# A change to a kernel

A Trainium2 kernel in raw Bass. Each change is traced through the code before it is run; then its result is given, and at the end why.

## The inputs

From the reference program:

~~~python
kernel_name = 'mk_cond_seq_d2_seqx_r4_6b415d'
~~~

The reference program's inputs, by name, type and shape:

~~~text
x: float32 [32, 64, 256]
cond_256: float32 [32, 64]
L0_cond_norm_w: float32 [256, 64]
L0_cond_up_w: float32 [2048, 256]
L0_cond_down_w: float32 [256, 1024]
L1_cond_Wd: float32 [128, 256]
L1_cond_bd: float32 [128]
L1_cond_Wu: float32 [256, 128]
L1_cond_bu: float32 [256]
L1_cond_Wdd: float32 [32768, 64]
L1_cond_bdd: float32 [32768]
L1_cond_Wdu: float32 [32768, 64]
L1_cond_bdu: float32 [32768]
~~~

## The kernel

This version passes the check below. Parts that the changes do not touch are left out, as marked.

~~~python
import concourse.bass as bass
from concourse import mybir
from contextlib import ExitStack
def build_program(nc, x, cond, norm_w, up_w, down_w, Wd, bd, Wu, bu, Wdd, bdd, Wdu, bdu, out):
    fp32, fp32r, bf16, i32 = mybir.dt.float32, mybir.dt.float32r, mybir.dt.bfloat16, mybir.dt.int32
    ALU, ACT, AX = mybir.AluOpType, mybir.ActivationFunctionType, mybir.AxisListType
    P = 128
    B, L, D = x.shape
    H = cond.shape[1]
    F = down_w.shape[1]
    N = Wd.shape[0]
    T = B * L // P
    BT = P // L
    KD = D // P
    KF = F // P
    FC = 512
    CH = F // FC
    G = P // 32
    HH = H // 32
    ND = N // T
    NU = D // T
    EPS, DELTA_SCALE, QMAX = 1e-6, 0.1, 127.0
    ROUND = 1.5 * 2.0 ** 23
    assert (P, B, L, D, H, F, N) == (128, 32, 64, 256, 64, 1024, 128)
    x_rows = x.rearrange("(t a) l d -> (a l) t d", a=BT)
# ... lines 26 to 29 left out
    with ctx:
        def sb(name, shape, dt=fp32):
            return ctx.enter_context(nc.sbuf_tensor(name, shape, dt))
        def pb(name, shape, dt=fp32):
            return ctx.enter_context(nc.psum_tensor(name, shape, dt))
        def sem(name):
            return ctx.enter_context(nc.semaphore(name))
        ident = sb("ident", [P, P])
        ident16 = sb("ident16", [P, P], bf16)
# ... lines 39 to 42 left out
        upT_hi = sb("upT_hi", [P, KD, 2 * F], fp32r)
        upT_lo = sb("upT_lo", [P, KD, 2 * F], fp32r)
        wqT = sb("wqT", [P, KF, D], bf16)
        WdT = sb("WdT", [P, KD, B, N])
        WuT = sb("WuT", [P, B, D])
        base_d = sb("base_d", [P, KD, N])
        base_u = sb("base_u", [P, D])
# ... lines 50 to 58 left out
        norm_sb = sb("norm_sb", [P, KD, H])
# ... lines 60 to 74 left out
        hid = sb("hid", [P, F])
        hidr = sb("hidr", [P, F])
        q16 = [sb(f"q16_{u}", [P, F], bf16) for u in range(2)]
# ... lines 78 to 85 left out
        down_nat = sb("down_nat", [P, KD, F])
        down16 = sb("down16", [P, KD, F], bf16)
        junk = sb("junk", [P, D], bf16)
        wd_nat = hid[:, 0:D]
        bdd_nat = hid[:, D:2 * D]
        wu_nat = hid[:, 2 * D:3 * D].rearrange("p (k n) -> p k n", n=N)
        bdu_nat = hid[:, 3 * D:4 * D].rearrange("p (k n) -> p k n", n=N)
        up_nat = x1T[:, :].rearrange("p (k d) -> p k d", d=D)
        val_ps = [pb(f"val_ps{c}", [P, FC]) for c in range(CH)]
        gate_ps = [pb(f"gate_ps{c}", [P, FC]) for c in range(CH)]
        q_ps = pb("q_ps", [P, KF, P], bf16)
        y_ps = pb("y_ps", [P, 512])
        t_ps = pb("t_ps", [P, 512])
        gen_ps = pb("gen_ps", [P, 512])
        scale_ps = y_ps[:, 384:384 + KD * B].rearrange("p (k b) -> p k b", b=B)
        wqT_ps = y_ps[:, :].bitcast(bf16).rearrange("p (k m) -> p k m", m=P)
        up_T_ps = [val_ps[0], val_ps[1], gate_ps[0], gate_ps[1]]
        dn_ps = [val_ps[0], gate_ps[0]]
        up_ps = [val_ps[1], gate_ps[1]]
        dnT_ps = gen_ps
        s_cond_in = sem("s_cond_in")
        s_bias_in = sem("s_bias_in")
        s_base_in = sem("s_base_in")
        s_x_in = [sem("s_x_in0"), sem("s_x_in1")]
        s_up_in = [sem(f"s_up_in{k}") for k in range(2)]
        s_down_in = sem("s_down_in")
# ... lines 112 to 119 left out
        s_scale = sem("s_scale")
# ... lines 121 to 123 left out
        s_upT_ps = sem("s_upT_ps")
        s_upT_hi = sem("s_upT_hi")
        s_upT_lo = sem("s_upT_lo")
        s_wabs = sem("s_wabs")
        s_wsum = sem("s_wsum")
        s_wscale = sem("s_wscale")
        s_wsteps = sem("s_wsteps")
        s_down16 = sem("s_down16")
        s_wqT_ps = sem("s_wqT_ps")
        s_wqT = sem("s_wqT")
        s_base = sem("s_base")
        s_baseT_ps = sem("s_baseT_ps")
        s_baseT = sem("s_baseT")
        s_cdiag = sem("s_cdiag")
        s_xr = sem("s_xr")
        s_xT_ps = sem("s_xT_ps")
        s_hT32 = sem("s_hT32")
# ... lines 141 to 149 left out
        s_hidr = sem("s_hidr")
        s_q = sem("s_q")
        s_qT_ps = sem("s_qT_ps")
        s_qT = sem("s_qT")
# ... lines 154 to 160 left out
        s_gd_ps = sem("s_gd_ps")
        s_gu_ps = sem("s_gu_ps")
        s_gd = sem("s_gd")
        s_gu = sem("s_gu")
# ... lines 165 to 171 left out
        UPG = 4
        UPN = 2 * F // P * KD // UPG
        XA = 4
        PRE = 2
        LAG = 3
        block = ctx.enter_context(nc.Block())
        def early(t, n):
            return isinstance(t, int) and t < n
        def over_tiles(engine, tile):
            for t in range(2):
                tile(t, t)
            with engine.Fori(2, T - 3, 2) as i:
                for u in range(2):
                    tile(i + u, u)
            for t in range(T - 2, T):
                tile(t, t % 2)
        def has_chunk(t):
            return not (isinstance(t, int) and t + PRE >= T)
        @block.sync
        def _(sp):
            def load_d(c, u):
                if not early(c, 2):
                    sp.wait_ge(s_tr_d, c - 1)
                sp.dma_start(nat_d[:, u, :].rearrange("p (q m) -> p q m", q=ND // G),
                             wdd_v[c]).then_inc(s_wdd_in[u], 16)
            def load_u(c, u):
                if not early(c, 2):
                    sp.wait_ge(s_tr_u, c - 1)
                sp.dma_start(nat_u[:, u, :].rearrange("p (q m) -> p q m", q=NU // G),
                             wdu_v[c]).then_inc(s_wdu_in[u], 16)
            x_v = x_sb[:, :].rearrange("p (t d) -> p t d", d=D)
            up_v = up_w.rearrange("(k p) d -> p k d", p=P)
            half = F // P
            load_d(0, 0)
            sp.dma_start(wd_nat[:, :], Wd).then_inc(s_base_in, 16)
            sp.dma_start(bdd_nat[:, :], bdd.rearrange("(n d) -> n d", d=D)).then_inc(s_base_in, 16)
            sp.dma_start(wu_nat[:, :, :], Wu.rearrange("(k p) n -> p k n", p=P)).then_inc(s_base_in, 16)
            sp.dma_start(bdu_nat[:, :, :], bdu.rearrange("(k p n) -> p k n", p=P, n=N)).then_inc(s_base_in, 16)
            sp.dma_start(x_v[:, 0:XA, :], x_rows[:, 0:XA, :]).then_inc(s_x_in[0], 16)
            load_u(0, 0)
            for k in range(2):
                sp.dma_start(up_nat[:, half * k:half * k + half, :],
                             up_v[:, half * k:half * k + half, :]).then_inc(s_up_in[k], 16)
            load_d(1, 1)
            load_u(1, 1)
            sp.dma_start(down_nat[:, :, :], down_w.rearrange("(k p) f -> p k f", p=P)).then_inc(s_down_in, 16)
            sp.dma_start(x_v[:, XA:T, :], x_rows[:, XA:T, :]).then_inc(s_x_in[1], 16)
            sp.dma_start(bd_sb[:, :], bd[:, None]).then_inc(s_bias_in, 16)
            sp.dma_start(bu_sb[:, :], bu[None, :].to_broadcast((P, D))).then_inc(s_bias_in, 16)
            with sp.Fori(2, T - 1, 2) as i:
                for u in range(2):
# ... lines 223 to 229 left out
        def _(pool):
# ... lines 231 to 248 left out
            def tile(t, u):
                if not (isinstance(t, int) and t + 2 >= T):
                    normalise(t + 2, u)
                if not early(t, 2):
                    add_bu(t - 2, u)
                if early(t, 1):
                    pool.wait_ge(s_wscale, 1)
                    nc.gpsimd.tensor_scalar(down_nat[:, :, :], down_nat[:, :, :], wscale[:, :], ROUND,
                                            ALU.mult, ALU.add).then_inc(s_wsteps, 1)
            for t in range(2):
                normalise(t, t)
            over_tiles(pool, tile)
            for t in range(T - 2, T):
                add_bu(t, t % 2)
        @block.scalar
        def _(act):
            for g in range(G):
                act.dma_start(cond4[32 * g:32 * g + 32, :], cond).then_inc(s_cond_in, 16)
            act.dma_start(norm_sb[:, :, :], norm_w.rearrange("(k p) h -> p k h", p=P)).then_inc(s_cond_in, 16)
            def square_sums(first, last):
                for t in range(first, last):
                    if t:
                        act.wait_ge(s_sumsq, t)
                    nc.scalar.activation(junk[:, :], x_sb[:, t * D:t * D + D], ACT.Square,
                                         accum_out=sumsq[:, t:t + 1]).then_inc(s_sumsq, 1)
            def hT_high(t, u):
                act.wait_ge(s_hT32, t + 1)
                if not early(t, 2):
                    act.wait_ge(s_u, CH * (t - 1))
                nc.scalar.activation(hT_hi[u][:, :, :], hT32[:, :, :], ACT.Copy).then_inc(s_hT_hi, 1)
            def gelu(t, c):
                act.wait_ge(s_u, CH * t + c + 1)
                if not early(t, 1):
                    act.wait_ge(s_hid, CH * (t - 1) + c + 1)
                nc.scalar.activation(gel[:, c, :], gate_ps[c][:, :], ACT.Gelu).then_inc(s_gel, 1)
            def copy_qT(t, u):
                act.wait_ge(s_qT_ps, t + 1)
                if not early(t, 2):
                    act.wait_ge(s_y, t - 1)
                nc.scalar.activation(qT[u][:, :, :], q_ps[:, :, :], ACT.Copy).then_inc(s_qT, 1)
            def copy_x1T(t):
                act.wait_ge(s_x1T_ps, t + 1)
                nc.scalar.activation(x1T[:, bass.ds(t * KD * P, KD * P)], t_ps[:, 0:KD * P],
                                     ACT.Copy).then_inc(s_x1T, 1)
            def quantise(t):
                act.wait_ge(s_istep, t + 1)
                if not early(t, 1):
                    act.wait_ge(s_q, t)
                nc.scalar.activation(hidr[:, :], hid[:, :], ACT.Copy, scale=istep[:, :],
                                     bias=ROUND).then_inc(s_hidr, 1)
            def tile(t, u):
                gelu(t, 0)
                if not early(t, 2):
                    copy_x1T(t - 2)
                if not early(t, 1):
                    copy_qT(t - 1, 1 - u)
                if not (isinstance(t, int) and t + 1 == T):
                    hT_high(t + 1, 1 - u)
                if early(t, 1):
                    act.wait_ge(s_down_in, 16)
                    nc.scalar.activation(down16[:, :, :], down_nat[:, :, :], ACT.Abs,
                                         accum_out=wabs[:, :]).then_inc(s_wabs, 1)
                    act.wait_ge(s_x_in[1], 16)
                    square_sums(XA, XA + 2)
                elif early(t, 2):
                    for k in range(KD):
                        act.wait_ge(s_wqT_ps, k + 1)
                        nc.scalar.activation(wqT[:, :, k * P:(k + 1) * P], wqT_ps[:, :, :],
                                             ACT.Copy).then_inc(s_wqT, 1)
                gelu(t, 1)
                if not (isinstance(t, int) and t + 1 == T):
                    quantise(t)
                if early(t, 1):
                    square_sums(XA + 2, XA + 6)
                elif early(t, 2):
                    square_sums(XA + 6, T)
            act.wait_ge(s_cn_T, 1)
            nc.scalar.activation(cT[:, :], y_ps[0:H, 0:B], ACT.Copy)
            nc.scalar.activation(normT[:, :], y_ps[0:H, P:P + D], ACT.Copy).then_inc(s_cn_sb, 1)
            act.wait_ge(s_baseT_ps, 1)
            nc.scalar.activation(base_d[:, :, :].rearrange("p k n -> p (k n)"), t_ps[:, 0:KD * N], ACT.Copy)
            nc.scalar.activation(base_u[:, :], t_ps[:, KD * N:KD * N + D], ACT.Copy).then_inc(s_baseT, 1)
            act.wait_ge(s_scale_ps, 1)
            nc.scalar.activation(scaleT[:, :, :], scale_ps, ACT.Copy, bias=1.0).then_inc(s_scale, 1)
            act.wait_ge(s_x_in[0], 16)
            square_sums(0, XA)
            for k in range(UPN):
                act.wait_ge(s_upT_ps, k + 1)
                kd, blk = k % KD, k // KD * UPG
                nc.scalar.activation(upT_hi[:, kd, blk * P:(blk + UPG) * P], up_T_ps[k % 4][:, :],
                                     ACT.Copy).then_inc(s_upT_hi, 1)
                if k == UPN // 2:
                    hT_high(0, 0)
            over_tiles(act, tile)
            def copy_dn(t, u):
                act.wait_ge(s_dn_ps, t + 1)
                if not early(t, 2):
                    act.wait_ge(s_dnT_ps, t - 1)
                nc.scalar.activation(dnc[u][:, :], dn_ps[u][:, 0:N], ACT.Copy).then_inc(s_dnc, 1)
            def relu(t, u):
                act.wait_ge(s_dnT_ps, t + 1)
                if not early(t, 2):
                    act.wait_ge(s_up_ps, t - 1)
                nc.scalar.activation(dn[u][:, :], dnT_ps[:, 0:P], ACT.Relu, bias=bd_sb[:, :]).then_inc(s_dn, 1)
            act.wait_ge(s_bias_in, 16 * 2)
            head = LAG + 3
            for t in range(head):
                copy_dn(t, t % 2)
                if t:
                    relu(t - 1, 1 - t % 2)
                if t == 1:
                    copy_x1T(T - 2)
                    quantise(T - 1)
                if t == LAG:
                    copy_qT(T - 1, 1)
                if t == LAG + 2:
# ... lines 365 to 371 left out
        def _(dve):
            chain = [0]
            def link(ins):
                chain[0] += 1
                ins.then_inc(s_dve, 1)
                dve.wait_ge(s_dve, chain[0])
# ... lines 378 to 401 left out
            def hT_low(t, u):
                dve.wait_ge(s_hT_hi, t + 1)
                if not early(t, 2):
                    dve.wait_ge(s_u, CH * (t - 1))
                nc.vector.tensor_tensor(hT_lo[u][:, :, :], hT32[:, :, :], hT_hi[u][:, :, :].bitcast(fp32),
                                        ALU.subtract).then_inc(s_hT_lo, 1)
            def transpose_d(c, u, loads):
                dve.wait_ge(s_wdd_in[u], 16 * loads)
                if not early(c, 1):
                    dve.wait_ge(s_gd_ps, c)
                for k in range(HH):
                    src = nat_d[:, u, :].rearrange("p (q r k h) -> p k q r h", k=HH, h=32, q=ND // G)
                    dst = tr_d[:, k, :, :].rearrange("p q (l r) -> p q r l", l=32)
                    last = nc.vector.transpose(dst, src[:, k])
                last.then_inc(s_tr_d, 1)
# ... lines 417 to 425 left out
            def weights_d(c):
                dve.wait_ge(s_gd_ps, c + 1)
                nc.vector.tensor_tensor(
                    WdT[:, :, :, bass.ds(c * ND, ND)].rearrange("p k b n -> p k n b"),
                    gen_ps[:, :].rearrange("p (k n b) -> p k n b", k=KD, b=B),
                    base_d[:, :, bass.ds(c * ND, ND)].unsqueeze(3).to_broadcast((P, KD, ND, B)),
                    ALU.add).then_inc(s_gd, 1)
            def weights_u(c):
                dve.wait_ge(s_gu_ps, c + 1)
                nc.vector.tensor_tensor(
                    WuT[:, :, bass.ds(c * NU, NU)].rearrange("p b d -> p d b"),
                    gen_ps[:, :].rearrange("p (d b) -> p d b", b=B),
                    base_u[:, bass.ds(c * NU, NU)].unsqueeze(2).to_broadcast((P, NU, B)),
                    ALU.add).then_inc(s_gu, 1)
            def hidden(t, c):
                dve.wait_ge(s_gel, CH * t + c + 1)
                if c == 0 and not early(t, 1):
                    dve.wait_ge(s_hidr, t)
                nc.vector.tensor_tensor(hid[:, c * FC:c * FC + FC], val_ps[c][:, :], gel[:, c, :],
                                        ALU.mult).then_inc(s_hid, 1)
            def residual(t, u):
                nc.vector.tensor_tensor(ystep[u][:, :], step[u][:, :], wmean[:, :], ALU.mult).then_inc(s_ystep, 1)
                dve.wait_ge(s_ystep, t + 1)
                dve.wait_ge(s_y, t + 1)
                if not early(t, 2):
                    dve.wait_ge(s_x1T_ps, t - 1)
                    dve.wait_ge(s_x1b, t - 1)
                nc.vector.scalar_tensor_tensor(x1[u][:, :], y_ps[:, 0:D], ystep[u][:, :],
                                               x_sb[:, bass.ds(t * D, D)], ALU.mult, ALU.add).then_inc(s_x1, 1)
            def low_part(k):
                kd, blk = k % KD, k // KD * UPG
                dve.wait_ge(s_upT_hi, k + 1)
                nc.vector.tensor_tensor(upT_lo[:, kd, blk * P:(blk + UPG) * P], up_T_ps[k % 4][:, :],
                                        upT_hi[:, kd, blk * P:(blk + UPG) * P].bitcast(fp32),
                                        ALU.subtract).then_inc(s_upT_lo, 1)
            dve.wait_ge(s_cond_in, 16 * 5)
            link(nc.vector.transpose(cond4T[:, :, :], cond4[:, :].rearrange("p (k h) -> p k h", h=32)))
            dve.wait_ge(s_cdiag, 1)
            for g in range(G):
                q = slice(32 * g, 32 * g + 32)
                nc.vector.tensor_scalar(cdiag[q, :, g, :], cond4T[q, :, :], DELTA_SCALE, None,
                                        ALU.mult).then_inc(s_cdiag, 1)
            transpose_d(0, 0, 1)
            dve.wait_ge(s_base_in, 64)
            nc.vector.scalar_tensor_tensor(wd_nat, bdd_nat, DELTA_SCALE, wd_nat, ALU.mult, ALU.add)
            nc.vector.scalar_tensor_tensor(wu_nat, bdu_nat, DELTA_SCALE, wu_nat, ALU.mult, ALU.add).then_inc(s_base, 1)
            transpose_u(0, 0, 1)
            dve.wait_ge(s_sumsq, XA)
            rms_of(0, XA)
            dve.wait_ge(s_baseT, 1)
            weights_d(0)
            weights_u(0)
            for k in range(UPN // 2):
                low_part(k)
            transpose_d(1, 1, 1)
            dve.wait_ge(s_scale, 1)
            hT_scale(0)
            low_part(UPN // 2)
            transpose_u(1, 1, 1)
            hT_low(0, 0)
            for k in range(UPN // 2 + 1, UPN):
                low_part(k)
            weights_d(1)
            transpose_d(2, 0, 2)
            def tile(t, u, loads):
                hidden(t, 0)
                if early(t, 1):
                    weights_u(1)
                    transpose_u(2, 0, 2)
                if has_chunk(t):
                    weights_d(t + PRE)
                if not (isinstance(t, int) and t + 1 == T):
                    hT_scale(t + 1)
                if not (isinstance(t, int) and t + 1 == T):
                    hT_low(t + 1, 1 - u)
                if loads is not None:
                    transpose_d(t + PRE + 1, 1 - u, loads)
                hidden(t, 1)
                if not early(t, 1):
                    residual(t - 1, 1 - u)
                dve.wait_ge(s_hid, CH * (t + 1))
                nc.vector.tensor_reduce(amax[:, :], hid[:, :], AX.X, ALU.max,
                                        apply_absolute_value=True).then_inc(s_amax, 1)
# ... lines 509 to 513 left out
                if early(t, 1):
                    dve.wait_ge(s_wsum, 1)
                    link(nc.vector.tensor_scalar(wmean[:, :], y_ps[:, 0:1], 1.0 / (D * F), 1e-5, ALU.mult, ALU.max))
                    nc.vector.reciprocal(wscale[:, :], wmean[:, :]).then_inc(s_wscale, 1)
                if has_chunk(t):
                    weights_u(t + PRE)
                dve.wait_ge(s_hidr, t + 1)
                if not early(t, 2):
                    dve.wait_ge(s_qT_ps, t - 1)
                nc.vector.tensor_scalar(q16[u][:, :], hidr[:, :], -ROUND, QMAX, ALU.add,
                                        ALU.min).then_inc(s_q, 1)
                if loads is not None:
                    transpose_u(t + PRE + 1, 1 - u, loads)
                if early(t, 1):
                    dve.wait_ge(s_wsteps, 1)
                    link(nc.vector.tensor_scalar(down_nat[:, :, :], down_nat[:, :, :], ROUND - 1.0, ROUND + 1.0,
                                                 ALU.max, ALU.min))
                    nc.vector.tensor_scalar(down16[:, :, :], down_nat[:, :, :], -ROUND, None,
                                            ALU.add).then_inc(s_down16, 1)
                elif early(t, 2):
                    dve.wait_ge(s_sumsq, T)
                    rms_of(XA, T)
            for t in range(2):
                tile(t, t, (t + PRE + 1) // 2 + 1)
            with dve.Fori(2, T - 5, 2) as i:
                for u in range(2):
                    tile(i + u, u, (i + u + PRE + 1) // 2 + 1)
            for t in range(T - 4, T):
                tile(t, t % 2, (t + PRE + 1) // 2 + 1 if t + PRE + 1 < T else None)
            def finish(t, u):
                dve.wait_ge(s_up_ps, t + 1)
                dve.wait_ge(s_x1b, t + 1)
                nc.vector.tensor_tensor(x1b[:, bass.ds(t * D, D)], up_ps[u][:, 0:D], x1b[:, bass.ds(t * D, D)],
                                        ALU.add).then_inc(s_fin, 1)
            for t in range(LAG):
                finish(t, t % 2)
            residual(T - 1, 1)
            finish(LAG, LAG % 2)
            with dve.Fori(LAG + 1, T - 1, 2) as i:
                for u in range(2):
                    finish(i + u, u)
        @block.tensor
        def _(pe):
            pe.wait_ge(s_ident, 2)
            pe.wait_ge(s_cond_in, 16 * 5)
            nc.tensor.transpose(y_ps[0:H, 0:B], cond4[0:B, :], ident[0:B, 0:B])
            for k in range(KD):
                last = nc.tensor.transpose(y_ps[0:H, P + k * P:2 * P + k * P], norm_sb[:, k, :], ident[:, :])
# ... lines 562 to 564 left out
                last = nc.tensor.matmul(scale_ps[:, k, :], normT[:, k * P:k * P + P], cT[:, :],
                                        start=True, stop=True)
            last.then_inc(s_scale_ps, 1)
            pe.wait_ge(s_base, 1)
            for k in range(KD):
                nc.tensor.transpose(t_ps[:, k * N:k * N + N], wd_nat[:, k * P:k * P + P], ident[:, :])
            for k in range(KD):
                last = nc.tensor.transpose(t_ps[:, KD * N + k * P:KD * N + k * P + P], wu_nat[:, k, :], ident[:, :])
            last.then_inc(s_baseT_ps, 1)
            pe.wait_ge(s_cdiag, 1 + G)
            def transpose_up(k):
                kd, blk = k % KD, k // KD * UPG
                pe.wait_ge(s_up_in[blk // (F // P)], 16)
                if k >= 4:
                    pe.wait_ge(s_upT_lo, k - 3)
                for j in range(UPG):
                    last = nc.tensor.transpose(up_T_ps[k % 4][:, j * P:j * P + P],
                                               up_nat[:, blk + j, kd * P:kd * P + P], ident[:, :])
                last.then_inc(s_upT_ps, 1)
            def transpose_x(t, u):
                pe.wait_ge(s_xr, t + 1)
                if early(t, 1):
                    pe.wait_ge(s_baseT, 1)
                else:
                    pe.wait_ge(s_hT32, t)
                if not early(t, 3):
                    pe.wait_ge(s_x1T, t - 2)
                for k in range(KD):
                    last = nc.tensor.transpose(t_ps[:, k * P:k * P + P], xr[u][:, k * P:k * P + P], ident[:, :])
                last.then_inc(s_xT_ps, 1)
            def up(t, u, c):
                if early(t, 1):
                    pe.wait_ge(s_upT_lo, UPN)
                else:
                    pe.wait_ge(s_hid, CH * (t - 1) + c + 1)
                if c == 0:
                    pe.wait_ge(s_hT_lo, t + 1)
# ... lines 602 to 607 left out
                last.then_inc(s_u, 1)
            def transpose_q(t, u):
                pe.wait_ge(s_q, t + 1)
                if not early(t, 1):
                    pe.wait_ge(s_qT, t)
                for k in range(KF):
                    last = nc.tensor.transpose(q_ps[:, k, :], q16[u][:, k * P:k * P + P], ident16[:, :])
                last.then_inc(s_qT_ps, 1)
            def transpose_w(k):
                pe.wait_ge(s_down16, 1)
                if k:
                    pe.wait_ge(s_wqT, k)
                for f in range(KF):
                    last = nc.tensor.transpose(wqT_ps[:, f, :], down16[:, k, f * P:f * P + P], ident16[:, :])
                last.then_inc(s_wqT_ps, 1)
            def down(t, u):
                pe.wait_ge(s_qT, t + 1)
                if early(t, 1):
                    pe.wait_ge(s_wqT, KD)
# ... lines 627 to 653 left out
            def transpose_x1(t, u, after_x):
                pe.wait_ge(s_x1, t + 1)
                pe.wait_ge(s_hT32, after_x)
                if not early(t, 1):
                    pe.wait_ge(s_x1T, t)
                for k in range(KD):
                    last = nc.tensor.transpose(t_ps[:, k * P:k * P + P], x1[u][:, k * P:k * P + P], ident[:, :])
                last.then_inc(s_x1T_ps, 1)
            generate_d(0)
            generate_u(0)
            for k in range(UPN // 2):
                transpose_up(k)
            transpose_x(0, 0)
            for k in range(UPN // 2, UPN):
                transpose_up(k)
            generate_d(1)
            def tile(t, u):
                up(t, u, 0)
                if early(t, 1):
                    generate_u(1)
                if not early(t, 2):
                    transpose_x1(t - 2, u, t + 1)
                if not early(t, 1):
                    transpose_q(t - 1, 1 - u)
                    if early(t, 2):
                        transpose_w(0)
                if has_chunk(t):
                    generate_d(t + PRE)
                if not (isinstance(t, int) and t + 1 == T):
                    transpose_x(t + 1, 1 - u)
                if early(t, 2) and not early(t, 1):
                    transpose_w(1)
                up(t, u, 1)
                if early(t, 1):
                    pe.wait_ge(s_scale, 1)
                    pe.wait_ge(s_wabs, 1)
                    nc.tensor.matmul(y_ps[:, 0:1], ones[:, :], wabs[:, :], start=True, stop=True).then_inc(s_wsum, 1)
                else:
                    down(t - 1, 1 - u)
                if has_chunk(t):
                    generate_u(t + PRE)
            over_tiles(pe, tile)
            def l1_down(t):
                pe.wait_ge(s_x1T, t + 1)
# ... lines 698 to 707 left out
            def l1_transpose(t):
                pe.wait_ge(s_dnc, t + 1)
                if t:
                    pe.wait_ge(s_dn, t)
                nc.tensor.transpose(dnT_ps[:, 0:P], dnc[t % 2][:, :], ident[:, :]).then_inc(s_dnT_ps, 1)
            def l1_up(t):
                pe.wait_ge(s_dn, t + 1)
                if t >= 2:
# ... lines 716 to 720 left out
                                            WuT[:, t * BT + a, :], start=True, stop=True)
                last.then_inc(s_up_ps, 1)
            pe.wait_ge(s_gd, T)
            pe.wait_ge(s_gu, T)
            for t in range(T + 2):
                if t < T:
                    l1_down(t)
                if 1 <= t <= T:
                    l1_transpose(t - 1)
                if t >= 2:
                    l1_up(t - 2)
                if t == 1:
                    transpose_x1(T - 2, 0, T)
                if t == LAG:
                    transpose_q(T - 1, 1)
# ... lines 736 to 739 left out
_INS = ["x", "cond_256", "L0_cond_norm_w", "L0_cond_up_w", "L0_cond_down_w", "L1_cond_Wd", "L1_cond_bd",
        "L1_cond_Wu", "L1_cond_bu", "L1_cond_Wdd", "L1_cond_bdd", "L1_cond_Wdu", "L1_cond_bdu"]
def kernel(**inputs):
# ... lines 743 to 748 left out
    for name in _INS:
        a = _np.ascontiguousarray(inputs[name])
        arrays[f"in_{name}"] = a
        args.append(nc.dram_tensor(f"in_{name}", a.shape, _mybir.dt.from_np(a.dtype), kind="ExternalInput").ap())
    shape = inputs["x"].shape
    args.append(nc.dram_tensor("out_0", shape, _mybir.dt.float32, kind="ExternalOutput").ap())
# ... lines 755 to 758 left out
~~~

## The check

Each version is built for the chip and then run in the instruction-level simulator with its race detector on. The run must end, and the outputs must be finite and agree with the reference within bounds. A version can fail by a data race, a semaphore race, a deadlock, NaN or inf, wrong values, a read of memory that it has not written, or a refusal by the build. The simulator fills memory that was never written with NaN and refuses most reads of bytes that still belong to an earlier tile.

## Change 1, to the kernel above

~~~diff
--- before.py
+++ after.py
@@ -86,10 +86,10 @@
         down_nat = sb("down_nat", [P, KD, F])
         down16 = sb("down16", [P, KD, F], bf16)
         junk = sb("junk", [P, D], bf16)
-        wd_nat = hid[:, 0:D]
-        bdd_nat = hid[:, D:2 * D]
-        wu_nat = hid[:, 2 * D:3 * D].rearrange("p (k n) -> p k n", n=N)
-        bdu_nat = hid[:, 3 * D:4 * D].rearrange("p (k n) -> p k n", n=N)
+        wd_nat = hidr[:, 0:D]
+        bdd_nat = hidr[:, D:2 * D]
+        wu_nat = hidr[:, 2 * D:3 * D].rearrange("p (k n) -> p k n", n=N)
+        bdu_nat = hidr[:, 3 * D:4 * D].rearrange("p (k n) -> p k n", n=N)
         up_nat = x1T[:, :].rearrange("p (k d) -> p k d", d=D)
         val_ps = [pb(f"val_ps{c}", [P, FC]) for c in range(CH)]
         gate_ps = [pb(f"gate_ps{c}", [P, FC]) for c in range(CH)]
@@ -98,12 +98,15 @@
         t_ps = pb("t_ps", [P, 512])
         gen_ps = pb("gen_ps", [P, 512])
         scale_ps = y_ps[:, 384:384 + KD * B].rearrange("p (k b) -> p k b", b=B)
-        wqT_ps = y_ps[:, :].bitcast(bf16).rearrange("p (k m) -> p k m", m=P)
-        up_T_ps = [val_ps[0], val_ps[1], gate_ps[0], gate_ps[1]]
+        wqT_ps = [y_ps[:, :].bitcast(bf16).rearrange("p (k m) -> p k m", m=P), q_ps[:, :, :]]
+        base_ps = y_ps
+        up_T_ps = [val_ps[1], gate_ps[1], val_ps[0], gate_ps[0],
+                   val_ps[1], gate_ps[1], q_ps[:, :, :].rearrange("p k m -> p (k m)").bitcast(fp32), t_ps]
         dn_ps = [val_ps[0], gate_ps[0]]
         up_ps = [val_ps[1], gate_ps[1]]
         dnT_ps = gen_ps
         s_cond_in = sem("s_cond_in")
+        s_norm_in = sem("s_norm_in")
         s_bias_in = sem("s_bias_in")
         s_base_in = sem("s_base_in")
         s_x_in = [sem("s_x_in0"), sem("s_x_in1")]
@@ -131,6 +134,7 @@
         s_down16 = sem("s_down16")
         s_wqT_ps = sem("s_wqT_ps")
         s_wqT = sem("s_wqT")
+        s_bdelta = sem("s_bdelta")
         s_base = sem("s_base")
         s_baseT_ps = sem("s_baseT_ps")
         s_baseT = sem("s_baseT")
@@ -172,8 +176,7 @@
         UPG = 4
         UPN = 2 * F // P * KD // UPG
         XA = 4
-        PRE = 2
-        LAG = 3
+        LAG = 4
         block = ctx.enter_context(nc.Block())
         def early(t, n):
             return isinstance(t, int) and t < n
@@ -185,8 +188,10 @@
                     tile(i + u, u)
             for t in range(T - 2, T):
                 tile(t, t % 2)
-        def has_chunk(t):
-            return not (isinstance(t, int) and t + PRE >= T)
+        def has_next(t):
+            return not (isinstance(t, int) and t + 1 == T)
+        def up_block(k):
+            return (k // 2 % 2 * 2 + k // 4) * UPG, k % KD
         @block.sync
         def _(sp):
             def load_d(c, u):
@@ -200,21 +205,22 @@
                 sp.dma_start(nat_u[:, u, :].rearrange("p (q m) -> p q m", q=NU // G),
                              wdu_v[c]).then_inc(s_wdu_in[u], 16)
             x_v = x_sb[:, :].rearrange("p (t d) -> p t d", d=D)
-            up_v = up_w.rearrange("(k p) d -> p k d", p=P)
-            half = F // P
+            up_v = up_w.rearrange("(g c j p) d -> c p g j d", p=P, c=CH, j=UPG)
+            up_nat_v = up_nat.rearrange("p (g c j) d -> p c g j d", c=CH, j=UPG)
+            sp.dma_start(x_v[:, 0:XA, :], x_rows[:, 0:XA, :]).then_inc(s_x_in[0], 16)
+            for g in range(2):
+                sp.dma_start(up_nat_v[:, 0, g], up_v[0][:, g]).then_inc(s_up_in[0], 16)
             load_d(0, 0)
+            for g in range(2):
+                sp.dma_start(up_nat_v[:, 1, g], up_v[1][:, g]).then_inc(s_up_in[1], 16)
             sp.dma_start(wd_nat[:, :], Wd).then_inc(s_base_in, 16)
             sp.dma_start(bdd_nat[:, :], bdd.rearrange("(n d) -> n d", d=D)).then_inc(s_base_in, 16)
             sp.dma_start(wu_nat[:, :, :], Wu.rearrange("(k p) n -> p k n", p=P)).then_inc(s_base_in, 16)
             sp.dma_start(bdu_nat[:, :, :], bdu.rearrange("(k p n) -> p k n", p=P, n=N)).then_inc(s_base_in, 16)
-            sp.dma_start(x_v[:, 0:XA, :], x_rows[:, 0:XA, :]).then_inc(s_x_in[0], 16)
             load_u(0, 0)
-            for k in range(2):
-                sp.dma_start(up_nat[:, half * k:half * k + half, :],
-                             up_v[:, half * k:half * k + half, :]).then_inc(s_up_in[k], 16)
             load_d(1, 1)
+            sp.dma_start(down_nat[:, :, :], down_w.rearrange("(k p) f -> p k f", p=P)).then_inc(s_down_in, 16)
             load_u(1, 1)
-            sp.dma_start(down_nat[:, :, :], down_w.rearrange("(k p) f -> p k f", p=P)).then_inc(s_down_in, 16)
             sp.dma_start(x_v[:, XA:T, :], x_rows[:, XA:T, :]).then_inc(s_x_in[1], 16)
             sp.dma_start(bd_sb[:, :], bd[:, None]).then_inc(s_bias_in, 16)
             sp.dma_start(bu_sb[:, :], bu[None, :].to_broadcast((P, D))).then_inc(s_bias_in, 16)
@@ -257,6 +263,12 @@
                                             ALU.mult, ALU.add).then_inc(s_wsteps, 1)
             for t in range(2):
                 normalise(t, t)
+            pool.wait_ge(s_base_in, 16 * 4)
+            nc.gpsimd.tensor_scalar(bdd_nat, bdd_nat, DELTA_SCALE, None, ALU.mult).then_inc(s_bdelta, 1)
+            nc.gpsimd.tensor_scalar(bdu_nat, bdu_nat, DELTA_SCALE, None, ALU.mult).then_inc(s_bdelta, 1)
+            pool.wait_ge(s_bdelta, 2)
+            nc.gpsimd.tensor_tensor(wd_nat, wd_nat, bdd_nat, ALU.add).then_inc(s_base, 1)
+            nc.gpsimd.tensor_tensor(wu_nat, wu_nat, bdu_nat, ALU.add).then_inc(s_base, 1)
             over_tiles(pool, tile)
             for t in range(T - 2, T):
                 add_bu(t, t % 2)
@@ -264,7 +276,7 @@
         def _(act):
             for g in range(G):
                 act.dma_start(cond4[32 * g:32 * g + 32, :], cond).then_inc(s_cond_in, 16)
-            act.dma_start(norm_sb[:, :, :], norm_w.rearrange("(k p) h -> p k h", p=P)).then_inc(s_cond_in, 16)
+            act.dma_start(norm_sb[:, :, :], norm_w.rearrange("(k p) h -> p k h", p=P)).then_inc(s_norm_in, 16)
             def square_sums(first, last):
                 for t in range(first, last):
                     if t:
@@ -296,49 +308,52 @@
                     act.wait_ge(s_q, t)
                 nc.scalar.activation(hidr[:, :], hid[:, :], ACT.Copy, scale=istep[:, :],
                                      bias=ROUND).then_inc(s_hidr, 1)
+            def high_part(k):
+                act.wait_ge(s_upT_ps, k + 1)
+                blk, kd = up_block(k)
+                nc.scalar.activation(upT_hi[:, kd, blk * P:(blk + UPG) * P], up_T_ps[k][:, :],
+                                     ACT.Copy).then_inc(s_upT_hi, 1)
             def tile(t, u):
                 gelu(t, 0)
+                if early(t, 1):
+                    for k in range(UPN // 2, UPN):
+                        high_part(k)
+                    act.wait_ge(s_baseT_ps, 1)
+                    nc.scalar.activation(base_d[:, :, :].rearrange("p k n -> p (k n)"), base_ps[:, 0:KD * N], ACT.Copy)
+                    nc.scalar.activation(base_u[:, :], base_ps[:, KD * N:KD * N + D], ACT.Copy).then_inc(s_baseT, 1)
                 if not early(t, 2):
                     copy_x1T(t - 2)
                 if not early(t, 1):
                     copy_qT(t - 1, 1 - u)
-                if not (isinstance(t, int) and t + 1 == T):
+                if has_next(t):
                     hT_high(t + 1, 1 - u)
+                gelu(t, 1)
                 if early(t, 1):
                     act.wait_ge(s_down_in, 16)
                     nc.scalar.activation(down16[:, :, :], down_nat[:, :, :], ACT.Abs,
                                          accum_out=wabs[:, :]).then_inc(s_wabs, 1)
-                    act.wait_ge(s_x_in[1], 16)
-                    square_sums(XA, XA + 2)
                 elif early(t, 2):
                     for k in range(KD):
                         act.wait_ge(s_wqT_ps, k + 1)
-                        nc.scalar.activation(wqT[:, :, k * P:(k + 1) * P], wqT_ps[:, :, :],
+                        nc.scalar.activation(wqT[:, :, k * P:(k + 1) * P], wqT_ps[k],
                                              ACT.Copy).then_inc(s_wqT, 1)
-                gelu(t, 1)
-                if not (isinstance(t, int) and t + 1 == T):
+                if has_next(t):
                     quantise(t)
                 if early(t, 1):
-                    square_sums(XA + 2, XA + 6)
+                    act.wait_ge(s_x_in[1], 16)
+                    square_sums(XA, XA + 4)
                 elif early(t, 2):
-                    square_sums(XA + 6, T)
+                    square_sums(XA + 4, T)
             act.wait_ge(s_cn_T, 1)
             nc.scalar.activation(cT[:, :], y_ps[0:H, 0:B], ACT.Copy)
             nc.scalar.activation(normT[:, :], y_ps[0:H, P:P + D], ACT.Copy).then_inc(s_cn_sb, 1)
-            act.wait_ge(s_baseT_ps, 1)
-            nc.scalar.activation(base_d[:, :, :].rearrange("p k n -> p (k n)"), t_ps[:, 0:KD * N], ACT.Copy)
-            nc.scalar.activation(base_u[:, :], t_ps[:, KD * N:KD * N + D], ACT.Copy).then_inc(s_baseT, 1)
+            act.wait_ge(s_x_in[0], 16)
+            square_sums(0, XA)
             act.wait_ge(s_scale_ps, 1)
             nc.scalar.activation(scaleT[:, :, :], scale_ps, ACT.Copy, bias=1.0).then_inc(s_scale, 1)
-            act.wait_ge(s_x_in[0], 16)
-            square_sums(0, XA)
-            for k in range(UPN):
-                act.wait_ge(s_upT_ps, k + 1)
-                kd, blk = k % KD, k // KD * UPG
-                nc.scalar.activation(upT_hi[:, kd, blk * P:(blk + UPG) * P], up_T_ps[k % 4][:, :],
-                                     ACT.Copy).then_inc(s_upT_hi, 1)
-                if k == UPN // 2:
-                    hT_high(0, 0)
+            for k in range(UPN // 2):
+                high_part(k)
+            hT_high(0, 0)
             over_tiles(act, tile)
             def copy_dn(t, u):
                 act.wait_ge(s_dn_ps, t + 1)
@@ -351,14 +366,15 @@
                     act.wait_ge(s_up_ps, t - 1)
                 nc.scalar.activation(dn[u][:, :], dnT_ps[:, 0:P], ACT.Relu, bias=bd_sb[:, :]).then_inc(s_dn, 1)
             act.wait_ge(s_bias_in, 16 * 2)
-            head = LAG + 3
+            head = LAG + 4
             for t in range(head):
                 copy_dn(t, t % 2)
                 if t:
                     relu(t - 1, 1 - t % 2)
                 if t == 1:
+                    quantise(T - 1)
+                if t == 2:
                     copy_x1T(T - 2)
-                    quantise(T - 1)
                 if t == LAG:
                     copy_qT(T - 1, 1)
                 if t == LAG + 2:
@@ -453,56 +469,51 @@
                 nc.vector.scalar_tensor_tensor(x1[u][:, :], y_ps[:, 0:D], ystep[u][:, :],
                                                x_sb[:, bass.ds(t * D, D)], ALU.mult, ALU.add).then_inc(s_x1, 1)
             def low_part(k):
-                kd, blk = k % KD, k // KD * UPG
                 dve.wait_ge(s_upT_hi, k + 1)
-                nc.vector.tensor_tensor(upT_lo[:, kd, blk * P:(blk + UPG) * P], up_T_ps[k % 4][:, :],
+                blk, kd = up_block(k)
+                nc.vector.tensor_tensor(upT_lo[:, kd, blk * P:(blk + UPG) * P], up_T_ps[k][:, :],
                                         upT_hi[:, kd, blk * P:(blk + UPG) * P].bitcast(fp32),
                                         ALU.subtract).then_inc(s_upT_lo, 1)
-            dve.wait_ge(s_cond_in, 16 * 5)
+            dve.wait_ge(s_cond_in, 16 * G)
             link(nc.vector.transpose(cond4T[:, :, :], cond4[:, :].rearrange("p (k h) -> p k h", h=32)))
             dve.wait_ge(s_cdiag, 1)
             for g in range(G):
                 q = slice(32 * g, 32 * g + 32)
                 nc.vector.tensor_scalar(cdiag[q, :, g, :], cond4T[q, :, :], DELTA_SCALE, None,
                                         ALU.mult).then_inc(s_cdiag, 1)
-            transpose_d(0, 0, 1)
-            dve.wait_ge(s_base_in, 64)
-            nc.vector.scalar_tensor_tensor(wd_nat, bdd_nat, DELTA_SCALE, wd_nat, ALU.mult, ALU.add)
-            nc.vector.scalar_tensor_tensor(wu_nat, bdu_nat, DELTA_SCALE, wu_nat, ALU.mult, ALU.add).then_inc(s_base, 1)
-            transpose_u(0, 0, 1)
             dve.wait_ge(s_sumsq, XA)
             rms_of(0, XA)
-            dve.wait_ge(s_baseT, 1)
-            weights_d(0)
-            weights_u(0)
             for k in range(UPN // 2):
                 low_part(k)
-            transpose_d(1, 1, 1)
             dve.wait_ge(s_scale, 1)
             hT_scale(0)
-            low_part(UPN // 2)
-            transpose_u(1, 1, 1)
             hT_low(0, 0)
-            for k in range(UPN // 2 + 1, UPN):
+            transpose_d(0, 0, 1)
+            for k in range(UPN // 2, UPN):
                 low_part(k)
-            weights_d(1)
-            transpose_d(2, 0, 2)
-            def tile(t, u, loads):
+            def quantised(t, u):
+                dve.wait_ge(s_hidr, t + 1)
+                if not early(t, 2):
+                    dve.wait_ge(s_qT_ps, t - 1)
+                nc.vector.tensor_scalar(q16[u][:, :], hidr[:, :], -ROUND, QMAX, ALU.add,
+                                        ALU.min).then_inc(s_q, 1)
+            def tile(t, u):
                 hidden(t, 0)
                 if early(t, 1):
-                    weights_u(1)
-                    transpose_u(2, 0, 2)
-                if has_chunk(t):
-                    weights_d(t + PRE)
-                if not (isinstance(t, int) and t + 1 == T):
+                    transpose_u(0, 0, 1)
+                    dve.wait_ge(s_baseT, 1)
+                weights_d(t)
+                if has_next(t):
                     hT_scale(t + 1)
-                if not (isinstance(t, int) and t + 1 == T):
                     hT_low(t + 1, 1 - u)
-                if loads is not None:
-                    transpose_d(t + PRE + 1, 1 - u, loads)
+                    transpose_d(t + 1, 1 - u, (t + 1) // 2 + 1)
+                if early(t, 2) and not early(t, 1):
+                    dve.wait_ge(s_wsteps, 1)
+                    link(nc.vector.tensor_scalar(down_nat[:, :, :], down_nat[:, :, :], ROUND - 1.0, ROUND + 1.0,
+                                                 ALU.max, ALU.min))
+                    nc.vector.tensor_scalar(down16[:, :, :], down_nat[:, :, :], -ROUND, None,
+                                            ALU.add).then_inc(s_down16, 1)
                 hidden(t, 1)
-                if not early(t, 1):
-                    residual(t - 1, 1 - u)
                 dve.wait_ge(s_hid, CH * (t + 1))
                 nc.vector.tensor_reduce(amax[:, :], hid[:, :], AX.X, ALU.max,
                                         apply_absolute_value=True).then_inc(s_amax, 1)
@@ -515,47 +526,34 @@
                     dve.wait_ge(s_wsum, 1)
                     link(nc.vector.tensor_scalar(wmean[:, :], y_ps[:, 0:1], 1.0 / (D * F), 1e-5, ALU.mult, ALU.max))
                     nc.vector.reciprocal(wscale[:, :], wmean[:, :]).then_inc(s_wscale, 1)
-                if has_chunk(t):
-                    weights_u(t + PRE)
-                dve.wait_ge(s_hidr, t + 1)
-                if not early(t, 2):
-                    dve.wait_ge(s_qT_ps, t - 1)
-                nc.vector.tensor_scalar(q16[u][:, :], hidr[:, :], -ROUND, QMAX, ALU.add,
-                                        ALU.min).then_inc(s_q, 1)
-                if loads is not None:
-                    transpose_u(t + PRE + 1, 1 - u, loads)
-                if early(t, 1):
-                    dve.wait_ge(s_wsteps, 1)
-                    link(nc.vector.tensor_scalar(down_nat[:, :, :], down_nat[:, :, :], ROUND - 1.0, ROUND + 1.0,
-                                                 ALU.max, ALU.min))
-                    nc.vector.tensor_scalar(down16[:, :, :], down_nat[:, :, :], -ROUND, None,
-                                            ALU.add).then_inc(s_down16, 1)
-                elif early(t, 2):
+                weights_u(t)
+                if has_next(t):
+                    quantised(t, u)
+                    transpose_u(t + 1, 1 - u, (t + 1) // 2 + 1)
+                if not early(t, 1):
+                    residual(t - 1, 1 - u)
+                if early(t, 2) and not early(t, 1):
                     dve.wait_ge(s_sumsq, T)
                     rms_of(XA, T)
-            for t in range(2):
-                tile(t, t, (t + PRE + 1) // 2 + 1)
-            with dve.Fori(2, T - 5, 2) as i:
-                for u in range(2):
-                    tile(i + u, u, (i + u + PRE + 1) // 2 + 1)
-            for t in range(T - 4, T):
-                tile(t, t % 2, (t + PRE + 1) // 2 + 1 if t + PRE + 1 < T else None)
+            over_tiles(dve, tile)
             def finish(t, u):
                 dve.wait_ge(s_up_ps, t + 1)
                 dve.wait_ge(s_x1b, t + 1)
                 nc.vector.tensor_tensor(x1b[:, bass.ds(t * D, D)], up_ps[u][:, 0:D], x1b[:, bass.ds(t * D, D)],
                                         ALU.add).then_inc(s_fin, 1)
             for t in range(LAG):
+                if t == 1:
+                    quantised(T - 1, 1)
                 finish(t, t % 2)
             residual(T - 1, 1)
-            finish(LAG, LAG % 2)
-            with dve.Fori(LAG + 1, T - 1, 2) as i:
+            with dve.Fori(LAG, T - 1, 2) as i:
                 for u in range(2):
                     finish(i + u, u)
         @block.tensor
         def _(pe):
             pe.wait_ge(s_ident, 2)
-            pe.wait_ge(s_cond_in, 16 * 5)
+            pe.wait_ge(s_cond_in, 16 * G)
+            pe.wait_ge(s_norm_in, 16)
             nc.tensor.transpose(y_ps[0:H, 0:B], cond4[0:B, :], ident[0:B, 0:B])
             for k in range(KD):
                 last = nc.tensor.transpose(y_ps[0:H, P + k * P:2 * P + k * P], norm_sb[:, k, :], ident[:, :])
@@ -565,26 +563,27 @@
                 last = nc.tensor.matmul(scale_ps[:, k, :], normT[:, k * P:k * P + P], cT[:, :],
                                         start=True, stop=True)
             last.then_inc(s_scale_ps, 1)
-            pe.wait_ge(s_base, 1)
-            for k in range(KD):
-                nc.tensor.transpose(t_ps[:, k * N:k * N + N], wd_nat[:, k * P:k * P + P], ident[:, :])
-            for k in range(KD):
-                last = nc.tensor.transpose(t_ps[:, KD * N + k * P:KD * N + k * P + P], wu_nat[:, k, :], ident[:, :])
-            last.then_inc(s_baseT_ps, 1)
-            pe.wait_ge(s_cdiag, 1 + G)
             def transpose_up(k):
-                kd, blk = k % KD, k // KD * UPG
-                pe.wait_ge(s_up_in[blk // (F // P)], 16)
-                if k >= 4:
-                    pe.wait_ge(s_upT_lo, k - 3)
+                blk, kd = up_block(k)
+                pe.wait_ge(s_up_in[k // (UPN // 2)], 16 * 2)
                 for j in range(UPG):
-                    last = nc.tensor.transpose(up_T_ps[k % 4][:, j * P:j * P + P],
+                    last = nc.tensor.transpose(up_T_ps[k][:, j * P:j * P + P],
                                                up_nat[:, blk + j, kd * P:kd * P + P], ident[:, :])
                 last.then_inc(s_upT_ps, 1)
+            def transpose_base():
+                pe.wait_ge(s_base, 2)
+                pe.wait_ge(s_scale, 1)
+                for k in range(KD):
+                    nc.tensor.transpose(base_ps[:, k * N:k * N + N], wd_nat[:, k * P:k * P + P], ident[:, :])
+                for k in range(KD):
+                    last = nc.tensor.transpose(base_ps[:, KD * N + k * P:KD * N + k * P + P], wu_nat[:, k, :],
+                                               ident[:, :])
+                last.then_inc(s_baseT_ps, 1)
             def transpose_x(t, u):
                 pe.wait_ge(s_xr, t + 1)
-                if early(t, 1):
-                    pe.wait_ge(s_baseT, 1)
+                if early(t, 2):
+                    if t:
+                        pe.wait_ge(s_upT_lo, UPN)
                 else:
                     pe.wait_ge(s_hT32, t)
                 if not early(t, 3):
@@ -594,7 +593,7 @@
                 last.then_inc(s_xT_ps, 1)
             def up(t, u, c):
                 if early(t, 1):
-                    pe.wait_ge(s_upT_lo, UPN)
+                    pe.wait_ge(s_upT_lo, UPN // CH * (c + 1))
                 else:
                     pe.wait_ge(s_hid, CH * (t - 1) + c + 1)
                 if c == 0:
@@ -608,17 +607,23 @@
                 last.then_inc(s_u, 1)
             def transpose_q(t, u):
                 pe.wait_ge(s_q, t + 1)
-                if not early(t, 1):
+                if early(t, 1):
+                    pe.wait_ge(s_upT_lo, UPN)
+                else:
                     pe.wait_ge(s_qT, t)
+                if early(t, 2) and not early(t, 1):
+                    pe.wait_ge(s_wqT, KD)
                 for k in range(KF):
                     last = nc.tensor.transpose(q_ps[:, k, :], q16[u][:, k * P:k * P + P], ident16[:, :])
                 last.then_inc(s_qT_ps, 1)
             def transpose_w(k):
                 pe.wait_ge(s_down16, 1)
                 if k:
-                    pe.wait_ge(s_wqT, k)
+                    pe.wait_ge(s_qT, 1)
+                else:
+                    pe.wait_ge(s_wscale, 1)
                 for f in range(KF):
-                    last = nc.tensor.transpose(wqT_ps[:, f, :], down16[:, k, f * P:f * P + P], ident16[:, :])
+                    last = nc.tensor.transpose(wqT_ps[k][:, f, :], down16[:, k, f * P:f * P + P], ident16[:, :])
                 last.then_inc(s_wqT_ps, 1)
             def down(t, u):
                 pe.wait_ge(s_qT, t + 1)
@@ -659,39 +664,40 @@
                 for k in range(KD):
                     last = nc.tensor.transpose(t_ps[:, k * P:k * P + P], x1[u][:, k * P:k * P + P], ident[:, :])
                 last.then_inc(s_x1T_ps, 1)
-            generate_d(0)
-            generate_u(0)
             for k in range(UPN // 2):
                 transpose_up(k)
             transpose_x(0, 0)
-            for k in range(UPN // 2, UPN):
-                transpose_up(k)
-            generate_d(1)
             def tile(t, u):
                 up(t, u, 0)
                 if early(t, 1):
-                    generate_u(1)
+                    for k, (free, n) in enumerate(((s_upT_lo, 1), (s_upT_lo, 2), (None, 0), (s_hT32, 1))):
+                        if free:
+                            pe.wait_ge(free, n)
+                        transpose_up(UPN // 2 + k)
+                    pe.wait_ge(s_cdiag, 1 + G)
+                generate_d(t)
                 if not early(t, 2):
                     transpose_x1(t - 2, u, t + 1)
-                if not early(t, 1):
+                if early(t, 1):
+                    transpose_base()
+                else:
                     transpose_q(t - 1, 1 - u)
-                    if early(t, 2):
-                        transpose_w(0)
-                if has_chunk(t):
-                    generate_d(t + PRE)
-                if not (isinstance(t, int) and t + 1 == T):
+                if has_next(t):
                     transpose_x(t + 1, 1 - u)
-                if early(t, 2) and not early(t, 1):
-                    transpose_w(1)
                 up(t, u, 1)
                 if early(t, 1):
-                    pe.wait_ge(s_scale, 1)
+                    generate_u(0)
+                    pe.wait_ge(s_baseT, 1)
                     pe.wait_ge(s_wabs, 1)
                     nc.tensor.matmul(y_ps[:, 0:1], ones[:, :], wabs[:, :], start=True, stop=True).then_inc(s_wsum, 1)
+                elif early(t, 2):
+                    for k in range(KD):
+                        transpose_w(k)
+                    generate_u(1)
+                    down(0, 0)
                 else:
                     down(t - 1, 1 - u)
-                if has_chunk(t):
-                    generate_u(t + PRE)
+                    generate_u(t)
             over_tiles(pe, tile)
             def l1_down(t):
                 pe.wait_ge(s_x1T, t + 1)
@@ -709,6 +715,8 @@
                 pe.wait_ge(s_dnc, t + 1)
                 if t:
                     pe.wait_ge(s_dn, t)
+                else:
+                    pe.wait_ge(s_gu, T)
                 nc.tensor.transpose(dnT_ps[:, 0:P], dnc[t % 2][:, :], ident[:, :]).then_inc(s_dnT_ps, 1)
             def l1_up(t):
                 pe.wait_ge(s_dn, t + 1)
@@ -721,7 +729,6 @@
                                             WuT[:, t * BT + a, :], start=True, stop=True)
                 last.then_inc(s_up_ps, 1)
             pe.wait_ge(s_gd, T)
-            pe.wait_ge(s_gu, T)
             for t in range(T + 2):
                 if t < T:
                     l1_down(t)
@@ -729,7 +736,7 @@
                     l1_transpose(t - 1)
                 if t >= 2:
                     l1_up(t - 2)
-                if t == 1:
+                if t == 2:
                     transpose_x1(T - 2, 0, T)
                 if t == LAG:
                     transpose_q(T - 1, 1)
~~~

### Trace

1. Hunks, in order. Constants: T=16, KD=2, CH=2, UPG=4, UPN=8, XA=4.
- wd_nat, bdd_nat, wu_nat, bdu_nat move from hid to hidr.
- wqT_ps becomes [y_ps, q_ps]; base_ps=y_ps; up_T_ps becomes eight entries; s_norm_in, s_bdelta added.
- PRE removed, LAG=4, has_next, up_block.
- SP: loads reordered; up_w in four DMAs, two per s_up_in.
- Pool: the base sum moves here from DVE.
- ACT: norm DMA on s_norm_in; high_part(4..7) and base copies move into tile 0; Abs and wqT copies move after gelu(t,1); head=8; tail reordered.
- DVE: base sum and prefetched chunks removed; weights_d(t), weights_u(t) in tile t; down16 quantising moves to tile 1; residual moves to the tile end; quantised(15) moves into the tail.
- PE: transpose_up loses its s_upT_lo wait; transpose_base; new waits in transpose_x, up, transpose_q, transpose_w; tile reordered; s_gu wait moves into l1_transpose(0); transpose_x1(14) at t==2.

2. up_block gives k=0,1 blk 0; k=2,3 blk 8; k=4,5 blk 4; k=6,7 blk 12. Row block is g·8+c·4+j, so c=0 holds blocks 0-3 and 8-11, the ones k=0..3 read. `pe.wait_ge(s_up_in[k // (UPN // 2)], 16 * 2)` is the full count of both DMAs. s_cond_in now has four DMAs, waited at 64; s_norm_in at 16.

3. Banks of up_T_ps: val1, gate1, val0, gate0, val1, gate1, q_ps, t_ps. q_ps is 1024 bf16 = 512 fp32 per partition, one bank, written with a 4-byte dtype.
- up(0,0,0) overwrites val0/gate0 after s_upT_lo≥4, which covers low_part(2), low_part(3), and through s_upT_hi the ACT reads.
- k=4 waits s_upT_lo≥1, k=5 waits ≥2: val1, gate1 released.
- k=6: q_ps has no earlier user.
- k=7: t_ps holds x^T(0), released by `(s_hT32, 1)`.
- ACT and DVE reads of one bank are serialised by `dve.wait_ge(s_upT_hi, k + 1)`.
- up(0,0,1) waits s_upT_lo≥8. transpose_x(1) and transpose_q(0) wait s_upT_lo≥8 before reusing t_ps and q_ps.

4. transpose_x(1) no longer waits s_hT32≥1 itself. PE passed that same wait before transpose_up(7), earlier in its stream. transpose_x(0) is the first writer of t_ps now that base moved out.

5. Pool base sum. Pool waits s_base_in≥64, scales bdd_nat and bdu_nat, waits s_bdelta≥2, then adds. The Trainium skill, "GPSIMD Engine Reference", warns that consecutive Pool instructions are not a barrier; the s_bdelta wait covers the read after write. Operands are SBUF fp32. PE waits s_base≥2, the full count. Is hidr overwritten by quantise(0) too early? On ACT, `act.wait_ge(s_baseT_ps, 1)` precedes quantise(0), and that increment sits on the last base transpose, with matmuls completing in order. The staging is consumed by then.

6. y_ps in tile 0. transpose_base writes columns 0..511 and waits s_scale≥1, the read of scale_ps; the cT/normT copies came before s_scale_ps. ACT copies out, s_baseT=1. The wsum matmul waits s_baseT≥1. DVE reads y_ps[:,0:1] after s_wsum, linked, then s_wscale=1. transpose_w(0) waits s_wscale≥1. transpose_w(1) writes q_ps after s_qT≥1. transpose_q(1) waits s_wqT≥2, and down(0) waits s_qT≥1 and s_wqT≥2. Each bank handover has a printed wait.

7. Deadlock search, preamble and tile 0. generate_d, generate_u, hT_scale, rms_of, normalise and parts of up, down and tile are left out; their waits are not assumed.
- ACT: square_sums(0,4), scale, high_part(0..3), hT_high(0) needing s_hT32≥1. DVE: rms_of, low_part(0..3), hT_scale(0), hT_low(0). PE transpose_x(0) needs s_xr≥1 from Pool normalise(0). No cycle.
- PE up(0,0,0), transpose_up(4..7). ACT gelu(0,0), high_part(4..7). DVE transpose_d(0), low_part(4..7), hidden(0,0), transpose_u(0), then waits s_baseT.
- PE generate_d(0), then transpose_base needs only Pool and s_scale. ACT copies, DVE weights_d(0) proceeds.
- PE transpose_x(1), up(0,1), generate_u(0), wsum needing s_wabs. ACT hT_high(1) needs hT_scale(1), reached after weights_d(0); gelu(0,1); Abs. DVE gets s_wsum, then weights_u(0), quantised(0).

8. Tile 1. Pool tile 0 first runs normalise(2,0), then waits s_wscale and raises s_wsteps; Pool tile 1 normalise(3,1) follows. DVE tile 1: hidden(1,0), weights_d(1), hT_scale(2) fed by PE transpose_x(2), then s_wsteps, s_down16. PE up(1,1) waits s_hid≥2, then transpose_w waits s_down16. ACT gelu(1,1) precedes its s_wqT_ps waits, so DVE hidden(1,1) is free. weights_u(1) waits generate_u(1), issued before down(0,0). quantise(1) follows the wqT copies; residual(0) waits s_y≥1 from down(0,0). No cycle. The down16 write by DVE follows the Abs write through s_wabs, s_wsum, s_wscale, s_wsteps.

9. Is rms_of(XA,T) early enough? It ends DVE tile 1 and waits s_sumsq≥16; ACT issues 4..7 in tile 0 and 8..15 in tile 1. normalise(4) sits in Pool tile 2 and feeds transpose_x(4) in PE tile 3. Nothing before the end of DVE tile 1 needs it.

10. Middle trip t=6, u=0. PE transpose_x1(4) waits s_x1≥5: residual(4) ends DVE tile 5 and needs s_y≥5, down(4) in PE tile 5. residual(5) writes x1[1] after s_x1T_ps≥4, raised in PE tile 5. transpose_d(7,1,4): buffer 1 carries loads 1,3,5,7, so 64. gen_ps order is d(t), u(t), d(t+1) on both PE and DVE, the same alternation of s_gd and s_gu counts. wmean is read by residual(0) well after its link. residual(t-1) now follows quantised(t), which needs s_hidr from ACT quantise(t), dependent only on the amax chain earlier in the tile. step[u] and ystep[u] are double-buffered; their writers are left out.

11. Tail. PE: waits s_gd≥16; l1_down(0) overwrites val0; its guards are left out, and weights_d(15) follows hidden(15,0) on DVE. l1_down(1) writes gate0, last read by gelu(15,0), before hidden(15,0). l1_transpose(0) writes gen_ps after s_gu≥16, and weights_u(15) follows hidden(15,1), so val1 and gate1 are free for l1_up.
- DVE: tile 15 ends with residual(14), needing down(14) from PE tile 15. finish(0) needs l1_up(0) at PE t=2. quantised(15) needs s_hidr≥16, ACT t=1 quantise(15), which waits s_q≥15, already met.
- PE t=2 transpose_x1(14) waits s_x1≥15, s_x1T≥14; ACT copies at t=2 after relu(1). relu(1) needs l1_transpose(1), PE t=2, issued earlier.
- PE t=4: l1_up(2) needs finish(0); transpose_q(15) needs s_q≥16, met after finish(0). ACT copy_qT(15) at t=4 follows copy_dn(4), relu(3), both fed at PE t=4.
- down(15) is in left-out lines; residual(15) follows finish(3), needing l1_up(3) at PE t=5. l1_up(6) at t=8 is the first to need finish(4).
- `dve.Fori(LAG, T - 1, 2)` covers 4..15 with u matching parity. head=8 is even; the rest of that loop is left out.

12. Weighing. No printed line leaves an access unordered, no wait takes a partial DMA count, and no cycle appears in the printed streams. The riskiest new access is transpose_up(7) and transpose_x(1) reusing t_ps, closed by `(s_hT32, 1)` and `pe.wait_ge(s_upT_lo, UPN)`. Residual risk lies in the left-out tail and generate lines. The version is expected to pass.

Verdict before the run: it passes the check (chance of passing: 66 in 100).

### Result

The version passed the check.

## Why change 1 passed

A near version failed with a data race:

~~~text
RaceCondition: Single-core race (core 0)
WRITE(base_d) without proper synchronization with prior op READ(base_d) which is DVE instruction #33, but this WRITE is only synchronized with DVE instructions through #25.
Prior Instruction I-579 : DVE TensorTensor wait:S[s_gd_ps]>=1 out=[dt.float32@WdT_set:[[8192, 128], [4096, 2], [1, 8], [128, 32]]] in=[dt.float32@gen_ps_set:[[512, 128], [1, 512]], dt.float32@base_d_set:[[256, 128], [128, 2], [1, 8], [0, 32]]] op=AluOpType.add  update:S[s_gd]++1
[cut]
~~~

From that version to this one:

~~~diff
--- before.py
+++ after.py
@@ -502,4 +502,5 @@
                 if early(t, 1):
                     transpose_u(0, 0, 1)
+                    dve.wait_ge(s_baseT, 1)
                 weights_d(t)
                 if has_next(t):
~~~

The tightest new edge is the first read of base_d. The change moves the base copies into ACT tile 0 and the first `weights_d` into DVE tile 0. `weights_d(0)` itself waits only `dve.wait_ge(s_gd_ps, c + 1)`, and PE now issues `generate_d(t)` before `transpose_base()`. So s_gd_ps can reach 1 before base_ps is even written.

The rule comes from the code: a cross-engine read with no barrier in between needs a wait that covers the write, for instance on a semaphore raised by the writer or by a later compute instruction of its engine, or through another engine that has waited on it. `dve.wait_ge(s_baseT, 1)`, placed just before `weights_d(t)` in tile 0, is that wait. ACT raises s_baseT on the base_u copy, issued right after the base_d copy; the Trainium skill, "PSUM — Partial Sum Buffer", gives the ScalarE queue as strict FIFO. The earlier passing kernel had the same wait before `weights_d(0)` in its preamble.

The near version lacks that one line. Its message names the read: I-579 waits only on s_gd_ps>=1, writes WdT and reads 8 columns of base_d (ND = 128/16), which is `weights_d(0)`. The read ran before the write. The writer's line is cut, but the only printed writer of base_d is the ACT copy. base_u was not exposed in the same way: `weights_u(0)` follows the s_wsum wait, and PE raises s_wsum after `pe.wait_ge(s_baseT, 1)`. Chip behaviour: not run.

The trace in hindsight. Steps 3, 6 and 7 decided it. Step 7 saw DVE wait on s_baseT, but only as a deadlock question; step 12 ranked the t_ps reuse riskiest and never named the base_d read.

Step 10 has two false statements. "their writers are left out": ystep[u] is written in the printed `residual`. "dependent only on the amax chain": `quantise` also waits `act.wait_ge(s_q, t)` for t≥1.

Resting on left-out lines: step 3 (s_hT32 releasing t_ps), step 6 (cT/normT order: no wait on s_cn_sb is printed, so "Each bank handover has a printed wait" is false as stated), step 10 (gen_ps alternation), step 11 (l1_up needing finish). The pass settles the tail and generate doubts for the simulator only.

To carry over. When a change moves a one-time setup copy and its first consumer into the first loop trip, check that the consumer's engine still waits on the copy's own semaphore, since its other waits may now be met earlier.
